# A change to a kernel

A Trainium2 kernel in raw Bass. Each change is traced through the code before it is run; then its result is given, and at the end why.

## The inputs

From the reference program:

~~~python
kernel_name = 'mk_prb_d2_jaxref_r8_1374e3'
~~~

The reference program's inputs, by name, type and shape:

~~~text
L0_attn_x: float32 [32, 256, 128]
L0_attn_W_qkv: float32 [128, 384]
L0_attn_W_out: float32 [128, 128]
L0_ffn_router_w: float32 [64, 128]
L0_ffn_e_bias: float32 [64]
L0_ffn_Wg: float32 [64, 128, 64]
L0_ffn_Wu: float32 [64, 128, 64]
L0_ffn_Wd: float32 [64, 64, 128]
L0_ffn_SWg: float32 [128, 128]
L0_ffn_SWu: float32 [128, 128]
L0_ffn_SWd: float32 [128, 128]
L1_attn_Wq: float32 [128, 128]
L1_attn_bq: float32 [128]
L1_attn_Wk: float32 [128, 128]
L1_attn_bk: float32 [128]
L1_attn_Wv: float32 [128, 128]
L1_attn_bv: float32 [128]
L1_attn_Wm1: float32 [256, 128]
L1_attn_bm1: float32 [128]
L1_attn_Wm2: float32 [128, 128]
L1_attn_bm2: float32 [128]
L1_attn_Wo: float32 [256, 128]
L1_attn_bo: float32 [128]
L1_ffn_gate_w: float32 [8, 128]
L1_ffn_w1: float32 [8, 256, 128]
L1_ffn_w2: float32 [8, 128, 256]
L1_ffn_w3: float32 [8, 256, 128]
~~~

## The kernel

This version passes the check below. Parts that the changes do not touch are left out, as marked.

~~~python
from contextlib import ExitStack
import concourse.bass as bass
import numpy as np
from concourse import mybir
FP32 = mybir.dt.float32
FP32R = mybir.dt.float32r
INT32 = mybir.dt.int32
ALU = mybir.AluOpType
ACT = mybir.ActivationFunctionType
AX = mybir.AxisListType.X
P = 128
SEQ = 256
TOKENS = 32 * SEQ
CHUNK = 512
ROWS = CHUNK // P
SEQS = CHUNK // SEQ
CHUNKS = TOKENS // CHUNK
HEADS, HEAD = 16, 8
ROPE_BASE = 500000.0
EXPERTS0, FF0, GROUPS0, TOP_GROUPS0, TOP0, SCALE0 = 64, 64, 8, 4, 8, 2.5
EXPERTS1, FF1, TOP1 = 8, 256, 2
WINDOW, TOP_KEYS = 4, 8
# ... lines 23 to 26 left out
FAR = -1.0e30
CHOSEN = -5.0e29
EPS_LN, EPS_DEN, EPS_W = 1e-5, 1e-6, 1e-20
KEYS = [(0, P), (P, SEQ)]
KEYCOLS = P + SEQ
STAGES_W = 10
DOWN_PART = 11
RING = 4
LAG = 3
TILES_UNDER_XS, TILES_UNDER_XST, TILES_UNDER_WEIGHTS = 9, 15, 27
HBUFS = 4
COEF_TILES = 4
COEF_RING = 3
COEF_LOADS = PAIRS0 // COEF_TILES
TILES = CHUNKS * TILES0
SPARSE = CHUNKS - 1
SPARE1 = EXPERTS1 - 1
BLOCKS1 = TOP1 * SPARSE + SPARE1
REGION = SPARSE * CHUNK
SLOTS = EXPERTS1 * REGION + SPARE1 * CHUNK
SPARSE_UNITS = BLOCKS1 * HALVES1
UNITS1 = SPARSE_UNITS + PARTS1
STEPS = TILES + UNITS1 + 8
ROW1 = P + 2
COMBINE = UNITS1 - 3
COMBINED = STEPS - TILES - COMBINE
KEY0 = 1 << 17
BUFS1 = 5
XPLACES = 8
XBUFS = 3
YRING = 7
SPLITS = TILES0 + PARTS1
ATTENTION0 = [(1, "keys0"), (2, "values0"), (2, "k_rope"), (5, "q"), (6, "q_cos"), (6, "q_swap"), (7, "q_sin"), (8, "q_min"),
              (12, "feat_exp"), (13, "q_feat"), (14, "k_feat"), (16, "kvsum"), (17, "kvmask"), (19, "num0"), (20, "num1"), (20, "mix0"),
              (24, "mix1"), (26, "mixT")]
FINISH0 = [(3, "yT"), (4, "y_add")]
ROUTE0 = [(0, "stats0"), (2, "norm0"), (4, "xT0"), (5, "x_lo0"), (8, "logit0"), (10, "score_exp"), (12, "sigmoid0"), (14, "sigmoid1"),
          (18, "choice"), (18, "pair4"), (19, "pair2"), (20, "pair1"), (21, "gtop"), (22, "gstrike"), (23, "groups"), (24, "top8"),
          (25, "strike"), (26, "weigh"), (28, "coefT")]
ROUTE0_SECOND = [(at + 2 if at < 10 else at + 1 if at < 14 else at, what) for at, what in ROUTE0]
ROUTE1 = [(5, "stats1"), (7, "norm1"), (8, "xT1"), (9, "x_lo1"), (10, "vl0"), (10, "vl1"), (11, "top1"), (12, "gate_exp"), (23, "softmax"), (30, "select"),
          (31, "prefix"), (39, "rank"), (40, "key"), (41, "first2"), (42, "slot"), (43, "send0"), (45, "send1"), (47, "send2"), (48, "send3"),
          (49, "send4"), (51, "send5"), (53, "send6"), (54, "send7")]
ROUTE1_LAST = [(5, "stats1"), (7, "norm1"), (8, "xT1"), (9, "x_lo1"), (10, "vl0"), (10, "vl1"), (11, "top1"), (12, "gate_exp"), (14, "softmax"), (15, "select"),
               (16, "prefix"), (17, "rank"), (18, "key"), (19, "first2"), (20, "slot"), (20, "table"), (21, "send0"), (21, "send1"), (22, "send2"), (22, "send3"),
               (23, "send4"), (23, "send5"), (24, "send6"), (24, "send7")]
ROUTE1_DENSE = [(5, "stats1"), (7, "norm1"), (8, "xT1"), (9, "x_lo1"), (10, "vl0"), (10, "vl1"), (11, "top1"), (12, "gate_exp"), (23, "softmax"), (28, "select"),
                (30, "gates"), (33, "gatesT")]
ATTENTION1 = [(10, "q1"), (11, "v1"), (12, "s0"), (13, "s0_mask"), (13, "s1"), (14, "s1_mask"), (15, "top"), (16, "strike0"), (17, "strike1"),
              (18, "attend_exp"), (21, "sum0"), (22, "sum1"), (23, "p0"), (23, "near"), (24, "p1"), (24, "self"), (25, "add1"), (26, "hear1"), (26, "mixa"),
              (26, "add2"), (27, "hear2"), (27, "mixa_add"), (27, "add3"), (28, "hear3"), (28, "add4"), (29, "hear4"), (32, "mixl"), (32, "mixl_add")]
ATTENTION1_UNITS = [(at if what == "v1" else at + 2, what) for at, what in ATTENTION1]
PREP1 = [(28, "w1"), (29, "fold"), (30, "fold_lo"), (31, "zero")]
FIRST_ROWS = [(-5, "xsT", 0), (-4, "xs_lo", 0), (-3, "xsT", 1), (-2, "xs_lo", 1)]
PROLOGUE = ["stats0", "norm0", "split", "split", "xT0", "split", "x_lo0", "split", "logit0", "split", "score_exp", "split", "gate0", "gate1",
            "sigmoid0", "sigmoid1", "choice", "pair4", "pair2", "pair1", "gtop", "gstrike", "groups", "top8", "strike", "weigh", "keys0",
            "coefT", "up0", "up1", "values0", "split", "split", "k_rope", "q", "q_cos", "split", "q_swap", "split"]
TILES_FIRST = 2
SPLITS_BEFORE = PROLOGUE.count("split")
SPLITS_FROM = 4
SPLITS_BEHIND = [[g - SPLITS_FROM + SPLITS_BEFORE] * (SPLITS_FROM <= g < TILES0 + SPLITS_FROM - SPLITS_BEFORE) +
                 [TILES0 + g // 2] * (g % 2 == 0 and g < 2 * PARTS1) for g in range(TILES0)]
SPLIT_ORDER = list(range(SPLITS_BEFORE)) + [part for parts in SPLITS_BEHIND for part in parts]
EARLY0 = [(1, "q_sin"), (1, "q_min"), (5, "feat_exp"), (7, "q_feat"), (8, "k_feat"), (10, "kvsum"), (11, "kvmask"), (12, "num0"), (13, "num1"), (13, "mix0"),
          (14, "mix1"), (16, "mixT")]
TAKES = {"xT0": "x_lo0", "logit0": "score_exp", "coefT": "coefT", "keys0": "keys0", "values0": "values0",
         "q": "q_cos", "q_swap": "q_sin", "kvsum": "kvmask", "num0": "mix0", "num1": "mix1", "mixT": "mixT", "yT": "y_add", "fold": "fold_lo",
         "xT1": "x_lo1", "vl0": "v1", "vl1": "v1", "rank": "key", "q1": "q1", "s0": "s0_mask", "s1": "s1_mask", "p0": "p0",
         "p1": "p1", "near": "near", "self": "add4", "mixa": "mixa_add", "mixl": "mixl_add", "xsT": "xs_lo", "ysT": "ys",
         "gatesT": "gatesT"}
def make_plan():
    plan = [[] for _ in range(STEPS)]
    prologue = []
    n = 0
    for what in PROLOGUE:
        if what == "split":
            prologue.append((what, n))
            n += 1
        else:
            prologue.append((what, 0))
    for g in range(TILES):
        c, j = divmod(g, TILES0)
        steps = [(FINISH0, c - 1)] if c > 0 else []
        steps += [(ATTENTION0 if c > 0 else EARLY0, c)]
        steps += [(ROUTE0 if c > 0 else ROUTE0_SECOND, c + 1)] if c + 1 < CHUNKS else []
        steps += [(ROUTE1 if c < SPARSE else ROUTE1_LAST, c - 1), (ATTENTION1, c - 1)] if c > 0 else [(PREP1, 0)]
        plan[g] += [(what, c - 2) for at, what in ROUTE1 if at == j + TILES0 and c > 1]
        plan[g] += [(what, key) for table, key in steps for at, what in table if at == j]
        if c == 0:
            plan[g] += [("split", SPLIT_ORDER.index(part)) for part in SPLITS_BEHIND[j]]
    for at, what, key in FIRST_ROWS:
        plan[TILES + at].append((what, key))
    for u, steps in enumerate(plan[TILES:]):
        t, f = divmod(u, HALVES1)
        if f == 0 and 3 <= t < BLOCKS1 + 3:
            steps += [("ys", t - 3)] + [(f"put{r}", t - 3) for r in range(ROWS)]
        if t + 2 < BLOCKS1:
            steps.append(("xs_lo" if f else "xsT", t + 2))
        if f == 1 and 2 <= t < BLOCKS1 + 2:
            steps.append(("ysT", t - 2))
        steps += [(what, CHUNKS - 1) for table in (FINISH0, ROUTE1_DENSE, ATTENTION1_UNITS) for at, what in table if at == u]
        steps += [("combine", c) for c in range(COMBINED) if u == COMBINE + c]
        steps += [(what, BLOCKS1) for at, what in ((3, "ysT"), (4, "last")) if u == UNITS1 - 1 + at]
    used, count, held, free = {}, [0, 0, 0], {}, [0, 1, 2]
    for g, steps in enumerate([prologue] + plan):
        for what, key in steps:
# ... lines 133 to 140 left out
def build_program(nc, x, ffn_w, att0_w, att0_f, att0_c, e_bias, att1_w, att1_f, att1_b, att1_c, common_c, out):
    ctx = ExitStack()
    with ctx:
        def sb(name, shape, dtype=FP32, within=ctx):
            return within.enter_context(nc.sbuf_tensor(name, [P] + list(shape), dtype))
        def sem(name):
            return ctx.enter_context(nc.semaphore(name))
        def dram(name, shape, dtype=FP32):
            return nc.dram_tensor(name, tuple(shape), dtype, kind="Internal").ap()
        slots_x = dram("slots_x", [SLOTS, ROW1])
        y_kept = dram("y_kept", [TOP1 * TOKENS + BLOCKS1 * CHUNK, P])
        x1_kept = dram("x1_kept", [CHUNKS, P, CHUNK])
        coef_kept = dram("coef_kept", [CHUNKS, EXPERTS0, CHUNK])
# ... lines 154 to 167 left out
        k_low = mix_a
        common = sb("common", [3 * P + 8 + 16 + 64 + BLOCKS1 + ROWS])
        ident, neg_before, neg_ones = common[:, 0:P], common[:, P:2 * P], common[:, 2 * P:3 * P]
        region0, steps16, upto8, numbers, row_of = (common[:, 3 * P + a:3 * P + b] for a, b in (
            (0, 8), (8, 24), (24, 88), (88, 88 + BLOCKS1), (88 + BLOCKS1, 88 + BLOCKS1 + ROWS)))
        w_out = sb("w_out", [P])
        stats = sb("stats", [2, ROWS, 6])
# ... lines 175 to 199 left out
        g_top = sb("g_top", [ROWS, 8])
        g_four = sb("g_four", [ROWS, 8])
        g_m = sb("g_m", [ROWS, GROUPS0])
        best0 = sb("best0", [ROWS, 8])
        wsum0 = sb("wsum0", [ROWS])
        causal = sb("causal", [KEYCOLS])
        w1 = sb("w1", [2, 3 * P], FP32R)
        w_vl = sb("w_vl", [P + EXPERTS1 + 2])
        w_local = sb("w_local", [P])
        b1 = sb("b1", [6])
        b_q, b_k, b_v, b_m1, b_m2, b_o = (b1[:, n:n + 1] for n in range(6))
        b_qk, b_qb = b_q, b_k
        q_key_bias = sb("q_key_bias", [ROWS])
        best1 = sb("best1", [ROWS, 8])
        top_neg = sb("top_neg", [ROWS])
        psum1 = sb("psum1", [ROWS])
        gate = sb("gate", [ROWS, EXPERTS1])
        gtop = sb("gtop", [ROWS, 8])
        gtwo = sb("gtwo", [ROWS, 8])
        gleft = sb("gleft", [ROWS, EXPERTS1])
        gsel = sb("gsel", [ROWS + 1, EXPERTS1])
        gsum = sb("gsum", [ROWS])
        gbefore = sb("gbefore", [ROWS + 1, EXPERTS1])
        left = sb("left", [EXPERTS1])
        gkey = sb("gkey", [ROWS, EXPERTS1])
        gkeys = sb("gkeys", [ROWS, 8])
        gmatch = sb("gmatch", [ROWS, TOP1, EXPERTS1])
        gw = sb("gw", [ROWS, TOP1])
        slot_of = sb("slot_of", [ROWS, TOP1], INT32)
        counted = sb("counted", [EXPERTS1, 16])
        tiles_e = sb("tiles_e", [EXPERTS1])
        upto = sb("upto", [EXPERTS1, EXPERTS1])
        ends = sb("ends", [EXPERTS1])
        past = sb("past", [BLOCKS1, EXPERTS1])
        expert_of = sb("expert_of", [BLOCKS1])
        begins = sb("begins", [BLOCKS1])
        y_to = sb("y_to", [XPLACES, ROWS], INT32)
        y_past = sb("y_past", [ROWS])
        y_row = sb("y_row", [XPLACES, ROWS])
        block_row = sb("block_row", [BLOCKS1], INT32)
        block_w = sb("block_w", [BLOCKS1], INT32)
        early = ExitStack()
        w_raw = sb("w_raw", [STAGES_W, 2, P], within=early)
        w_split = sb("w_split", [2, 2, 2, P], FP32R, within=early)
        raw1 = sb("raw1", [4 * P + EXPERTS1], within=early)
        f1 = sb("f1", [4 * P], within=early)
        w_m2T, w_ol, w_og, w_kT = (f1[:, n * P:(n + 1) * P] for n in range(4))
        early.close()
        qT = sb("qT", [CHUNK])
        kT = sb("kT", [CHUNK])
        v1 = sb("v1", [CHUNK])
        scores = sb("scores", [SEQS, KEYCOLS])
        rest = sb("rest", [SEQS, KEYCOLS])
        near = sb("near", [SEQS, WINDOW + SEQ])
        msg = sb("msg", [3, CHUNK])
        ffn0 = ExitStack()
        w_gu = sb("w_gu", [TILES0, 2, 2, P], FP32R, within=ffn0)
        w_dn = sb("w_dn", [TILES0, P], within=ffn0)
        ffn0.close()
        at_rows = ExitStack()
        xs = sb("xs", [XPLACES, ROWS, ROW1], within=at_rows)
        xsT = sb("xsT", [XBUFS, 2, CHUNK], FP32R, within=at_rows)
        at_rows.close()
        y_back = sb("y_back", [XPLACES * ROWS * ROW1 + XBUFS * 2 * CHUNK])[:, 0:YRING * TOP1 * CHUNK].rearrange("p (b k n) -> p b k n", b=YRING, k=TOP1)
        w_block = sb("w_block", [BUFS1, HALVES1, 2, 2, P], FP32R)
        w_down = sb("w_down", [BUFS1, HALVES1, P])
        ys = sb("ys", [BUFS1, ROWS, P])
        x1_back = sb("x1_back", [SPARSE - 6, CHUNK])
        raw0 = silu_h[:, :, :].rearrange("p a b -> p (a b)")[:, 0:2 * P]
        def bank(name):
            return ctx.enter_context(nc.psum_tensor(name, [P, CHUNK], FP32))
        ps_gate = [bank("ps_gate0"), bank("ps_gate1")]
        ps_up = [bank("ps_up0"), bank("ps_up1")]
# ... lines 273 to 281 left out
        sent = [sem("sent0"), sem("sent1")]
        wb_in, wd_in = ([sem(f"{n}{b}") for b in range(BUFS1)] for n in ("wb_in", "wd_in"))
        xs_in, landed = ([sem(f"{n}{b}") for b in range(XPLACES)] for n in ("xs_in", "landed"))
        y_in = [sem(f"y_in{n}") for n in range(YRING)]
        pe_gate, pe_up, pe_down, pe_mix = (sem(n) for n in ("pe_gate", "pe_up", "pe_down", "pe_mix"))
# ... lines 287 to 305 left out
        dve_add, act_msg, pool_heard = (sem(n) for n in ("dve_add", "act_msg", "pool_heard"))
        act_xshi, dve_y_row, pool_y_to, dve_out, dve_last = (sem(n) for n in ("act_xshi", "dve_y_row", "pool_y_to", "dve_out", "dve_last"))
        dve_own = sem("dve_own")
        prologue, plan, used = make_plan()
        def done(what, key):
            b, n = used[what, key]
            return side_done[b], n + 1
        def read(what, key):
            b, n = used[what, key]
            return side_read[b], n + 1
        def wait_bank(eng, what, key):
            b, n = used[what, key]
            if n > 0:
                eng.wait_ge(side_read[b], n)
            return ps_side[b]
        def side_bank(what, key):
            return ps_side[used[what, key][0]]
        def f32(ap):
            return ap.bitcast(FP32)
        def seqs(ap):
            return ap.rearrange("p (s t) -> p s t", s=SEQS)
        def sent_all(eng, c):
            eng.wait_ge(sent[c % 2], 16 * TOP1 * ROWS * (c // 2 + 1))
        def x1_at(c):
            if c < SPARSE - 6:
                return x1_back[:, c]
            if c < SPARSE - 2:
                return coef_b[:, 2, c - SPARSE + 6]
            return (kf, qf)[c - SPARSE + 2][:, :]
        def pair(s):
            return range(2 * s, 2 * s + 2)
        def by_row(ap):
            return ap.rearrange("p (r e) -> p r e", r=ROWS)
        def flat(ap):
            return ap.rearrange("p r d -> p (r d)")
        def tile_of(g):
            return divmod(g, TILES0)
        def scaled_before(g):
            if g >= TILES:
                return CHUNKS * PAIRS0 + max(g - TILES - SPARSE_UNITS, 0)
            c, j = tile_of(g)
            return c * PAIRS0 + j
        def dense(g):
            return TILES + SPARSE_UNITS <= g < TILES + UNITS1
        def scaled(g):
            return dense(g) or g < TILES and g % TILES0 < PAIRS0
# ... lines 352 to 357 left out
        def sync(eng):
            def load_weights(n):
                eng.dma_start(w_raw[:, n % STAGES_W], ffn_w[SPLIT_ORDER[n], :, 0:2 * P].rearrange("p (k d) -> p k d", k=2)).then_inc(w_in[n % STAGES_W], 16)
            def load_x(c):
                eng.dma_start(xres[:, c % RING], x_rows[c]).then_inc(x_in[c % RING], 16)
            def clear(c):
                if c == 0:
                    eng.wait_ge(pool_clear, 2)
                    eng.dma_start(slots_x[EXPERTS1 * REGION:].rearrange("(p m r) d -> p m (r d)", p=P, m=SPARE1),
                                  flat(empty).unsqueeze(1).to_broadcast([P, SPARE1, ROWS * ROW1])).then_inc(zero_out, 16)
                rows = slots_x[0:EXPERTS1 * REGION].rearrange("(e c p r) d -> c p e (r d)", e=EXPERTS1, c=SPARSE, p=P)[c]
                eng.wait_ge(zero_out, 16 * (c + 1))
                eng.dma_start(rows, flat(empty).unsqueeze(1).to_broadcast([P, EXPERTS1, ROWS * ROW1])).then_inc(zero_out, 16)
# ... lines 371 to 379 left out
            def load_down(n):
                these = slice(n * DOWN_PART, (n + 1) * DOWN_PART)
                eng.dma_start(w_dn[:, these], ffn_w[these, :, 2 * P:].rearrange("n p d -> p n d")).then_inc(w_dn_in[n], 16)
            def load_rest(n):
                if n == 1:
# ... lines 385 to 400 left out
            def keep_coef(c):
                eng.wait_ge(*read("coefT", c))
                eng.dma_start(coef_kept[c], coefT[0:EXPERTS0, :]).then_inc(coef_out, 16)
                eng.wait_ge(coef_out, 16 * (c + 1))
            def load_coef_tile(k):
                rows = coef_kept[0].rearrange("(t h) n -> h t n", h=2)
                for h in range(2):
                    eng.dma_start(coef_b[h * FF0:(h + 1) * FF0, 0, k], rows[h, k].partition_broadcast(FF0)).then_inc(coef_first[k], 16)
# ... lines 409 to 431 left out
            def keep_x1(c):
                eng.wait_ge(*read("mixl", c))
                eng.dma_start(x1_kept[c], flat(xres[:, c % RING])).then_inc(x1_out, 16)
            def load_x1(c):
                eng.dma_start(x1_at(c), x1_kept[c]).then_inc(x1_in, 16)
            def load_y(c):
                if c >= YRING:
                    eng.wait_ge(dve_out, c - YRING + 1)
                eng.dma_start(y_back[:, c % YRING], y_rows[c]).then_inc(y_in[c % YRING], 16)
            def store_out(c):
                eng.wait_ge(dve_out, c + 1)
                eng.dma_start(out_rows[c], x1_at(c).rearrange("p (r d) -> p r d", r=ROWS)).then_inc(stored, 16)
# ... lines 444 to 471 left out
            for t in range(BLOCKS1 + EXPERTS1 - BUFS1):
# ... lines 473 to 484 left out
                if t == 20:
                    eng.wait_ge(gates_out, 16)
                    for q in range(2):
                        eng.dma_start(coef_b[:, q], gates_kept[q * COEF_TILES:(q + 1) * COEF_TILES].partition_broadcast(P)).then_inc(gates_in, 16)
            eng.wait_ge(pe_up, TILES + SPARSE_UNITS)
            for b in range(XPLACES):
                eng.wait_ge(landed[b], 16 * ROWS * len(range(b, BLOCKS1, XPLACES)))
            for c in range(YRING):
                load_y(c)
# ... lines 494 to 501 left out
        def load_coef(eng, c, k):
            q = c * COEF_LOADS + k
            if q >= COEF_RING:
                eng.wait_ge(dve_h, COEF_TILES * (q - COEF_RING + 1))
            rows = coef_kept[c].rearrange("(t h) n -> h t n", h=2)
            for h in range(2):
                eng.dma_start(coef_b[h * FF0:(h + 1) * FF0, q % COEF_RING],
                              rows[h, k * COEF_TILES:(k + 1) * COEF_TILES].partition_broadcast(FF0)).then_inc(coef_in[q % COEF_RING], 16)
        def load_rows(eng, t):
            if t >= XPLACES:
                eng.wait_ge(*read("ysT", t - XPLACES))
            row = eng.value_load(block_row[0:1, t:t + 1], min_val=0, max_val=SLOTS - CHUNK)
            eng.dma_start(flat(xs[:, t % XPLACES]), slots_x[bass.ds(row, CHUNK)].rearrange("(p r) d -> p (r d)", p=P)).then_inc(xs_in[t % XPLACES], 16)
        def load_weights1(eng, t):
            if t >= BUFS1:
                eng.wait_ge(pe_down, TILES + HALVES1 * (t - BUFS1 + 1))
            if t < BLOCKS1:
                part = eng.value_load(block_w[0:1, t:t + 1], min_val=0, max_val=PARTS1 - HALVES1)
                mine = bass.ds(part, HALVES1)
            else:
                mine = slice(HALVES1 * (t - BLOCKS1), HALVES1 * (t - BLOCKS1 + 1))
            eng.dma_start(f32(w_block[:, t % BUFS1]).rearrange("p h a b d -> p h (a b d)"),
                          w_kept[mine].rearrange("h p d -> p h d")).then_inc(wb_in[t % BUFS1], 16)
            eng.dma_start(w_down[:, t % BUFS1], ffn1_w[mine, :, 2 * P:].rearrange("h p d -> p h d")).then_inc(wd_in[t % BUFS1], 16)
        def tensor(eng):
            def mm3(dst, w, m, start=True, stop=True):
                eng.matmul(dst, w[0], m[0], start=start, stop=False)
                eng.matmul(dst, w[1], m[0], start=False, stop=False)
                return eng.matmul(dst, w[0], m[1], start=False, stop=stop)
            def halves(key):
                return xnT[:, key % 2, 0], xnT[:, key % 2, 1]
            def halves1():
                return xnT1[:, 0], xnT1[:, 1]
            def w0_part(lo, hi):
                return w0[:, 0, lo:hi], w0[:, 1, lo:hi]
            def w1_part(n):
                return w1[:, 0, n * P:(n + 1) * P], w1[:, 1, n * P:(n + 1) * P]
            def transposes(ps, rows, n=ROWS):
                for r in range(n):
                    ins = eng.transpose(ps[:, r * P:(r + 1) * P], rows[:, r * P:(r + 1) * P], ident)
                return ins
            def first_products(g):
                c, j = tile_of(g)
                gu = w_gu[:, j]
                eng.wait_ge(*read("xT0", c))
                if c == 0:
                    eng.wait_ge(pool_wlo, SPLIT_ORDER.index(j) + 1)
                if g >= 2:
                    eng.wait_ge(act_silu, g - 1)
                mm3(ps_gate[g % 2][:, :], (gu[:, 0, 0], gu[:, 0, 1]), halves(c)).then_inc(pe_gate)
                if g >= 2:
                    eng.wait_ge(dve_h1, g - 1)
                mm3(ps_up[g % 2][:, :], (gu[:, 1, 0], gu[:, 1, 1]), halves(c)).then_inc(pe_up)
            def h_ready(g):
                if scaled(g):
                    eng.wait_ge(dve_h, scaled_before(g) + 1)
                else:
                    eng.wait_ge(dve_h1, g + 1)
# ... lines 560 to 572 left out
            def first_of_unit(u):
# ... lines 574 to 579 left out
                else:
                    xt = xsT[:, t % XBUFS, 0], xsT[:, t % XBUFS, 1]
                    eng.wait_ge(*read("xsT", t))
                eng.wait_ge(wb_in[t % BUFS1], 16 * (t // BUFS1 + 1))
                eng.wait_ge(act_silu, g - 1)
                mm3(ps_gate[g % 2][:, :], (w[:, 0, 0], w[:, 0, 1]), xt).then_inc(pe_gate)
                eng.wait_ge(dve_h1, g - 1)
                mm3(ps_up[g % 2][:, :], (w[:, 1, 0], w[:, 1, 1]), xt).then_inc(pe_up)
            def last_of_unit(u):
                g = TILES + u
                t, f = divmod(u, HALVES1)
                h_ready(g)
                eng.wait_ge(wd_in[t % BUFS1], 16 * (t // BUFS1 + 1))
                first, last = (u == SPARSE_UNITS, u == UNITS1 - 1) if dense(g) else (f == 0, f == HALVES1 - 1)
                if first:
                    eng.wait_ge(act_y, CHUNKS + t)
                eng.matmul(ps_y[:, :], w_down[:, t % BUFS1, f], silu_h[:, g % HBUFS], start=first, stop=last).then_inc(pe_down)
            def step(what, key):
                if what in ("gate0", "gate1"):
# ... lines 599 to 685 left out
                elif what in ("s0", "s1"):
                    s = int(what[1])
                    eng.wait_ge(*read("q1", key))
                    eng.wait_ge(act_keys, key + 1)
                    for n, (at, width) in enumerate(KEYS):
# ... lines 691 to 701 left out
                elif what == "mixa":
                    eng.wait_ge(*read("vl0", key))
                    eng.wait_ge(*read("vl1", key))
                    eng.wait_ge(*read("p0", key))
                    eng.wait_ge(*read("p1", key))
                    for r, v, (s, k) in MIX1:
                        ins = eng.matmul(ps[:, r * P:(r + 1) * P], scores[:, s, k * P:(k + 1) * P], v1[:, v * P:(v + 1) * P],
# ... lines 709 to 715 left out
                elif what == "xsT":
                    eng.wait_ge(xs_in[key % XPLACES], 16 * (key // XPLACES + 1))
                    for r in range(ROWS):
                        ins = eng.transpose(ps[:, r * P:(r + 1) * P], xs[:, key % XPLACES, r, 0:P], ident)
# ... lines 720 to 741 left out
        def vector(eng):
            own = [0]
            def keep(ins):
                own[0] += 1
                ins.then_inc(dve_own)
            def wait_own():
                eng.wait_ge(dve_own, own[0])
# ... lines 749 to 761 left out
            def times_up(g):
                s = g % HBUFS
                eng.wait_ge(act_silu, g + 1)
                eng.wait_ge(pe_up, g + 1)
                eng.tensor_tensor(silu_h[:, s], ps_up[g % 2][:, :], silu_h[:, s], ALU.mult).then_inc(dve_h1)
            def layer_stats(layer, c):
                for r in range(ROWS):
                    ins = eng.bn_stats(stats[:, layer, r], xres[:, c % RING, r])
                keep(ins)
                wait_own()
                for r in range(ROWS):
                    ins = eng.bn_aggr(mean_var[:, layer, r], stats[:, layer, r])
                keep(ins)
                wait_own()
                eng.tensor_scalar(rstd[:, layer], mean_var[:, layer, :, 1], EPS_LN, None, ALU.add)
                eng.tensor_scalar(shift[:, layer], mean_var[:, layer, :, 0], -1.0, None, ALU.mult).then_inc(dve_var[layer])
            def step(what, key):
                c = key
# ... lines 780 to 952 left out
                elif what == "select":
# ... lines 954 to 963 left out
                    wait_own()
                    eng.tensor_scalar(gsel[:, 0:ROWS], gleft[:, :, :], CHOSEN, None, ALU.is_le).then_inc(dve_sel)
                elif what == "key":
                    ranks = side_bank("rank", c)[:, 0:ROWS * EXPERTS1].rearrange("p (r e) -> p r e", r=ROWS)
# ... lines 968 to 1009 left out
                elif what in ("s0_mask", "s1_mask"):
# ... lines 1011 to 1016 left out
                    if c > 0:
                        eng.wait_ge(*done("mixa", c - 1))
                    eng.wait_ge(dve_logit1, SEQS * (c + 1))
                    for r, (of, at, wd) in enumerate(place):
# ... lines 1021 to 1024 left out
                elif what == "top":
                    eng.wait_ge(*read("s0", c))
                    eng.wait_ge(*read("s1", c))
                    for r, (s, at, wd) in enumerate(place):
                        ins = eng.max(best1[:, r], scores[:, s, at:at + wd])
# ... lines 1030 to 1039 left out
                elif what in ("sum0", "sum1"):
# ... lines 1041 to 1045 left out
                    ins.then_inc(dve_sum)
                elif what in ("add1", "add2", "add3", "add4"):
                    k = int(what[3])
                    slot = 0 if k == 1 else 1 + k % 2
                    if k == 1:
                        eng.wait_ge(*done("self", c))
                        eng.wait_ge(*read("near", c))
                        if c > 0:
                            eng.wait_ge(*done("mixl", c - 1))
                    elif k == 4:
                        eng.wait_ge(pool_heard, 3 * c + 1)
                    elif c > 0:
                        eng.wait_ge(pool_heard, 3 * c)
                    ins = eng.tensor_tensor(seqs(msg[:, slot]), seqs(side_bank("self", c)[:, :]), near[:, :, WINDOW - k:WINDOW - k + SEQ], ALU.add)
                    ins.then_inc(read("self", c)[0] if k == WINDOW else dve_add)
                elif what == "mixa_add":
                    ps = side_bank("mixa", c)
                    eng.wait_ge(dve_sum, SEQS * (c + 1))
                    keep(eng.reciprocal(psum1[:, :], psum1[:, :]))
                    eng.wait_ge(*done("mixa", c))
                    wait_own()
                    for r in range(ROWS):
                        ins = eng.scalar_tensor_tensor(xres[:, c % RING, r], ps[:, r * P:(r + 1) * P], psum1[:, r:r + 1], xres[:, c % RING, r],
                                                       ALU.mult, ALU.add)
                    ins.then_inc(read("mixa", c)[0])
                elif what == "mixl_add":
                    eng.wait_ge(*done("mixl", c))
                    eng.wait_ge(*read("mixa", c))
                    eng.tensor_tensor(flat(xres[:, c % RING]), side_bank("mixl", c)[:, :], flat(xres[:, c % RING]), ALU.add).then_inc(read("mixl", c)[0])
                elif what == "table":
                    by_block = [P, BLOCKS1, EXPERTS1]
                    eng.wait_ge(*read("rank", SPARSE - 1))
                    keep(eng.tensor_tensor(left[:, :], region0, left[:, :], ALU.subtract))
# ... lines 1079 to 1082 left out
                    keep(eng.tensor_reduce(tiles_e[:, :], counted[:, :, :], axis=AX, op=ALU.add))
                    wait_own()
                    keep(eng.tensor_tensor(upto[:, :, :], tiles_e[:, :].unsqueeze(1).to_broadcast([P, EXPERTS1, EXPERTS1]),
                                           upto8.rearrange("p (e f) -> p e f", e=EXPERTS1), ALU.mult))
                    wait_own()
                    keep(eng.tensor_reduce(ends[:, :], upto[:, :, :], axis=AX, op=ALU.add))
                    wait_own()
                    keep(eng.tensor_tensor(past[:, :, :], numbers.unsqueeze(2).to_broadcast(by_block), ends[:, :].unsqueeze(1).to_broadcast(by_block), ALU.is_ge))
                    wait_own()
                    keep(eng.tensor_reduce(expert_of[:, :], past[:, :, :], axis=AX, op=ALU.add))
                    wait_own()
                    keep(eng.tensor_tensor(past[:, :, :], past[:, :, :], tiles_e[:, :].unsqueeze(1).to_broadcast(by_block), ALU.mult))
                    wait_own()
                    keep(eng.tensor_reduce(begins[:, :], past[:, :, :], axis=AX, op=ALU.add))
                    eng.tensor_scalar(block_w[:, :], expert_of[:, :], float(EXPERTS1 - 1), float(HALVES1), ALU.min, ALU.mult)
                    wait_own()
                    keep(eng.tensor_tensor(begins[:, :], numbers, begins[:, :], ALU.subtract))
                    wait_own()
                    keep(eng.scalar_tensor_tensor(begins[:, :], expert_of[:, :], float(REGION // CHUNK), begins[:, :], ALU.mult, ALU.add))
                    wait_own()
                    eng.tensor_scalar(block_row[:, :], begins[:, :], float(CHUNK), None, ALU.mult).then_inc(dve_table)
                elif what == "combine":
                    combine(c)
                elif what == "last":
                    eng.wait_ge(*done("ysT", key))
                    eng.wait_ge(*read("mixl", CHUNKS - 1))
                    mine = flat(xres[:, (CHUNKS - 1) % RING])
                    eng.tensor_tensor(mine, side_bank("ysT", key)[:, :], mine, ALU.add).then_inc(dve_last)
                elif what == "xs_lo":
                    eng.wait_ge(act_xshi, key + 1)
                    eng.tensor_tensor(xsT[:, key % XBUFS, 1], side_bank("xsT", key)[:, :], f32(xsT[:, key % XBUFS, 0]), ALU.subtract).then_inc(
                        read("xsT", key)[0])
                    eng.wait_ge(xs_in[key % XPLACES], 16 * (key // XPLACES + 1))
                    if key > 0:
                        eng.wait_ge(dve_y_row, key)
                    if key >= XPLACES:
                        eng.wait_ge(pool_y_to, (key - XPLACES) // 2 + 1)
                    to = xs[:, key % XPLACES, :, P + 1]
                    keep(eng.tensor_scalar(y_past[:, :], to, float(TOP1 * TOKENS), float(key * CHUNK), ALU.is_ge, ALU.mult))
                    wait_own()
                    eng.tensor_tensor(y_row[:, key % XPLACES], to, y_past[:, :], ALU.add).then_inc(dve_y_row)
                elif what == "ys":
                    eng.wait_ge(*done("ysT", key))
                    if key >= BUFS1:
                        eng.wait_ge(landed[(key - BUFS1) % XPLACES], 16 * ROWS * ((key - BUFS1) // XPLACES + 1))
                    eng.tensor_tensor(ys[:, key % BUFS1], side_bank("ysT", key)[:, :].rearrange("p (r d) -> p r d", r=ROWS),
                                      xs[:, key % XPLACES, :, P].unsqueeze(2).to_broadcast([P, ROWS, P]), ALU.mult).then_inc(read("ysT", key)[0])
            def combine(c):
                if c == 0:
                    eng.wait_ge(x1_in, 16 * SPARSE)
                eng.wait_ge(y_in[c % YRING], 16 * (c // YRING + 1))
                keep(eng.tensor_tensor(x1_at(c), y_back[:, c % YRING, 0], x1_at(c), ALU.add))
                wait_own()
                eng.tensor_tensor(x1_at(c), y_back[:, c % YRING, 1], x1_at(c), ALU.add).then_inc(dve_out)
            eng.memset(minus_half[:, :], -0.5)
            eng.memset(g_four[:, :, :], -FAR)
            eng.memset(gtwo[:, :, :], -FAR)
            eng.memset(gsel[:, :, :], 0.0)
            eng.memset(v0[:, :, P:], 1.0).then_inc(dve_const)
            for n, (what, key) in enumerate(prologue):
                step(what, key)
                if n == 0:
                    eng.wait_ge(act_w0, 1)
                    eng.tensor_tensor(w0[:, 1], raw0, f32(w0[:, 0]), ALU.subtract).then_inc(dve_w0)
            for g in range(STEPS):
                if g >= 1:
                    times_coef(g - 1)
                if TILES_FIRST <= g < TILES + UNITS1:
                    times_up(g)
                for what, key in plan[g]:
                    step(what, key)
            for c in range(COMBINED, SPARSE):
                combine(c)
        def scalar(eng):
            def silu(g):
                s = g % HBUFS
                if g >= HBUFS:
                    eng.wait_ge(pe_down, g - HBUFS + 1)
                else:
                    eng.wait_ge(dve_w0, 1)
                eng.wait_ge(pe_gate, g + 1)
                eng.activation(silu_h[:, s], ps_gate[g % 2][:, :], ACT.Silu).then_inc(act_silu)
            def y_out(c):
                if c > 0:
                    eng.wait_ge(*done("yT", c - 1))
                eng.wait_ge(pe_down, (c + 1) * TILES0)
                eng.copy(yT[:, :], ps_y[:, :]).then_inc(act_y)
            def ys_out_of_bank(t):
                eng.wait_ge(*(done("ysT", t - 1) if t > 0 else done("yT", CHUNKS - 1)))
                eng.wait_ge(pe_down, TILES + (HALVES1 * (t + 1) if t < BLOCKS1 else UNITS1))
                eng.activation(yT[:, :], ps_y[:, :], ACT.Identity, bias=b_o).then_inc(act_y)
            def layer_norm(layer, c):
                rows = rows0[:, :].rearrange("p (r d) -> p r d", r=ROWS) if layer == 0 else rows1[:, c % 2, :, 0:P]
                eng.wait_ge(pool_rstd[layer], 2 * (c + 1))
                for r in range(ROWS):
                    ins = eng.activation(rows[:, r], xres[:, c % RING, r], ACT.Identity, bias=shift[:, layer, r:r + 1],
                                         scale=rstd[:, layer, r:r + 1])
                ins.then_inc(act_norm[layer])
            def step(what, key):
# ... lines 1182 to 1184 left out
                elif what == "split":
# ... lines 1186 to 1189 left out
                    if part < TILES0:
                        eng.copy(w_gu[:, part, :, 0], raw).then_inc(act_whi)
                    else:
                        k = part - TILES0
                        if k >= 2:
# ... lines 1195 to 1214 left out
                elif what == "xT1":
# ... lines 1216 to 1223 left out
                    else:
                        eng.wait_ge(*done("s1", c - 1))
                    eng.copy(kT[:, :], side_bank("xT1", c)[:, :]).then_inc(act_keys)
                elif what == "score_exp":
# ... lines 1228 to 1270 left out
                elif what == "q1":
                    eng.wait_ge(*done("q1", c))
                    if c == 0:
                        eng.wait_ge(*read("fold", 0))
                    eng.activation(qT[:, :], side_bank("q1", c)[:, :], ACT.Identity, bias=b_qk).then_inc(read("q1", c)[0])
                elif what == "attend_exp":
                    eng.wait_ge(dve_strike1, SEQS * (c + 1))
# ... lines 1278 to 1281 left out
                elif what == "v1":
                    eng.wait_ge(dve_logit1, SEQS * (c + 1))
                    if c > 0:
                        eng.wait_ge(*done("mixa", c - 1))
                    for s in range(SEQS):
                        values = side_bank(f"vl{s}", c)[:, 0:2 * (P + EXPERTS1 + 2)].rearrange("p (r n) -> p r n", r=2)[:, :, 0:P]
                        eng.wait_ge(*done(f"vl{s}", c))
                        eng.copy(v1[:, s * SEQ:(s + 1) * SEQ].rearrange("p (r d) -> p r d", r=2), values).then_inc(read(f"vl{s}", c)[0])
                elif what in ("p0", "p1"):
                    eng.wait_ge(*done(what, c))
                    eng.copy(scores[:, int(what[1])], side_bank(what, c)[:, 0:KEYCOLS]).then_inc(read(what, c)[0])
                elif what == "near":
                    eng.wait_ge(*done("near", c))
                    eng.wait_ge(pool_zero, 1)
                    eng.copy(near[:, :, WINDOW:], seqs(side_bank("near", c)[:, :])).then_inc(read("near", c)[0])
                elif what in ("hear1", "hear2", "hear3", "hear4"):
                    k = int(what[4])
# ... lines 1299 to 1316 left out
            for g in range(STEPS):
                u = g - LAG - TILES
                if 0 <= g - LAG < TILES and (g - LAG + 1) % TILES0 == 0:
                    y_out((g - LAG + 1) // TILES0 - 1)
                if TILES_FIRST <= g < TILES + UNITS1:
                    silu(g)
                if 0 <= u < SPARSE_UNITS and u % HALVES1 == HALVES1 - 1:
                    ys_out_of_bank(u // HALVES1)
                elif u == UNITS1 - 1:
                    ys_out_of_bank(BLOCKS1)
                for what, key in plan[g]:
                    step(what, key)
        def gpsimd(eng):
            def step(what, key, g=0):
                c = key
                if what == "split":
# ... lines 1333 to 1335 left out
                    if SPLIT_ORDER[n] < TILES0:
                        gu = w_gu[:, SPLIT_ORDER[n]]
                        eng.tensor_tensor(gu[:, :, 1], raw, f32(gu[:, :, 0]), ALU.subtract).then_inc(pool_wlo)
                    else:
                        part = w_split[:, (SPLIT_ORDER[n] - TILES0) % 2]
                        eng.tensor_tensor(part[:, :, 1], raw, f32(part[:, :, 0]), ALU.subtract).then_inc(pool_wlo)
                elif what in ("stats0", "stats1"):
                    layer = int(what[5])
                    if layer == 0 and c == 0:
                        eng.wait_ge(dve_const, 1)
                    eng.wait_ge(dve_var[layer], c + 1)
                    eng.tensor_tensor(rstd[:, layer], rstd[:, layer], minus_half[:, :], ALU.pow).then_inc(pool_rstd[layer])
                    eng.wait_ge(pool_rstd[layer], 2 * c + 1)
                    eng.tensor_tensor(shift[:, layer], shift[:, layer], rstd[:, layer], ALU.mult).then_inc(pool_rstd[layer])
                elif what == "k_rope":
                    eng.wait_ge(*read("keys0", c))
                    eng.tensor_tensor(kf[:, :], kf[:, :], tmp0[:, :], ALU.add).then_inc(pool_krope)
                elif what == "q_swap":
                    eng.wait_ge(pool_krope, c + 1)
                    if c > 0:
                        eng.wait_ge(pe_mix, c)
                    eng.tensor_scalar(k_low[:, :], kf[:, :], 0.0, None, ALU.min).then_inc(pool_kmin)
                elif what == "q_sin":
                    eng.wait_ge(*read("q", c))
                    eng.wait_ge(*read("q_swap", c))
                    eng.tensor_tensor(qf[:, :], qf[:, :], tmp0[:, :], ALU.add).then_inc(pool_qrope)
                elif what == "q_min":
                    eng.wait_ge(pool_qrope, c + 1)
                    eng.tensor_scalar(tmp0[:, :], qf[:, :], 0.0, None, ALU.min).then_inc(pool_qmin)
                elif what == "q_feat":
                    eng.wait_ge(act_qrelu, c + 1)
                    eng.tensor_tensor(qf[:, :], qf[:, :], tmp0[:, :], ALU.add).then_inc(pool_qfeat)
                elif what == "prefix":
                    eng.wait_ge(dve_sel, c + 1)
                    if c > 0:
                        eng.wait_ge(*done("rank", c - 1))
                    else:
                        eng.memset(gbefore[:, 0], 0.0).then_inc(pool_before)
                    if c > 0:
                        eng.sem_inc(pool_before, 1)
                    for r in range(ROWS):
                        if r == 0:
                            eng.tensor_copy(gbefore[:, 1], gsel[:, 0]).then_inc(pool_before)
                        else:
                            eng.wait_ge(pool_before, (ROWS + 1) * c + r + 1)
                            eng.tensor_tensor(gbefore[:, r + 1], gbefore[:, r], gsel[:, r], ALU.add).then_inc(pool_before)
                elif what.startswith("put"):
                    r = int(what[3])
                    if r == 0 and c % 2 == 0:
                        n = min(2, BLOCKS1 - c)
                        eng.wait_ge(dve_y_row, c + n)
                        these = slice(c % XPLACES, c % XPLACES + n)
                        eng.tensor_copy(y_to[:, these], y_row[:, these]).then_inc(pool_y_to)
                        eng.wait_ge(pool_y_to, c // 2 + 1)
                    if r == 0:
                        eng.wait_ge(*read("ysT", c))
                    eng.indirect_dma_start(y_kept, bass.IndirectOffsetOnAxis(y_to[:, c % XPLACES, r:r + 1], 0), ys[:, c % BUFS1, r], None).then_inc(landed[c % XPLACES], 16)
                elif what == "zero":
                    eng.wait_ge(*done("fold", 0))
                    for k in range(2):
                        eng.wait_ge(w_kept_out[k], 16 * PARTS1 // 2)
                    eng.memset(near[:, :, 0:WINDOW], 0.0).then_inc(pool_zero)
                elif what.startswith("send"):
                    k, r = divmod(int(what[4]), ROWS)
                    if r == 0:
                        eng.wait_ge(dve_gw, c + 1)
                        eng.wait_ge(act_norm[1], c + 1)
                        if k > 0:
                            eng.wait_ge(sent[c % 2], 16 * ROWS * (TOP1 * (c // 2) + k))
                        eng.tensor_copy(rows1[:, c % 2, :, P], gw[:, :, k])
                        eng.tensor_scalar(rows1[:, c % 2, :, P + 1], row_of, float(k * TOKENS + c * CHUNK), None, ALU.add).then_inc(pool_mark)
                        eng.wait_ge(dve_slot, c + 1)
                        eng.wait_ge(zero_out, 16 * (c + 2))
                        eng.wait_ge(pool_mark, TOP1 * c + k + 1)
                    eng.wait_ge(pe_gate, g + 1)
                    eng.indirect_dma_start(slots_x, bass.IndirectOffsetOnAxis(slot_of[:, r, k:k + 1], 0), rows1[:, c % 2, r], None).then_inc(sent[c % 2], 16)
                elif what in ("hear2", "hear3", "hear4"):
                    k = int(what[4])
                    eng.wait_ge(act_msg, WINDOW * c + k)
                    if k > 2:
                        eng.wait_ge(pool_heard, 3 * c + k - 2)
                    eng.tensor_tensor(msg[:, 0], msg[:, 0], msg[:, 1 + k % 2], ALU.add).then_inc(pool_heard)
            eng.memset(empty[:, :, :], 0.0).then_inc(pool_clear)
            for n, (what, key) in enumerate(prologue):
                step(what, key)
                if n == 0:
                    eng.wait_ge(common_in, 16)
                    eng.wait_ge(pool_clear, 1)
                    eng.tensor_scalar(empty[:, :, P + 1], row_of, float(TOP1 * TOKENS), None, ALU.add).then_inc(pool_clear)
            for g in range(STEPS):
                for what, key in plan[g]:
                    step(what, key, g)
        block = ctx.enter_context(nc.Block())
        @block.sync
        def _(eng):
            sync(eng)
        @block.tensor
        def _(eng):
            tensor(eng)
        @block.vector
        def _(eng):
            vector(eng)
        @block.scalar
        def _(eng):
            scalar(eng)
        @block.gpsimd
        def _(eng):
            gpsimd(eng)
def shape_constants():
    ident = np.eye(P, dtype=np.float32)
    neg_before = -(np.arange(P)[:, None] < np.arange(P)[None, :]).astype(np.float32)
    neg_ones = -np.ones((P, P), np.float32)
    region0 = KEY0 - REGION * np.arange(EXPERTS1)
    steps16 = CHUNK * np.arange(16)
    upto8 = (np.arange(EXPERTS1)[None, :] <= np.arange(EXPERTS1)[:, None]).reshape(-1)
    small = np.concatenate([region0, steps16, upto8, np.arange(BLOCKS1)]).astype(np.float32)
    common = np.concatenate([ident, neg_before, neg_ones, np.broadcast_to(small, (P, small.size)),
                             ROWS * np.arange(P)[:, None] + np.arange(ROWS)[None, :]], 1)
    head = np.arange(P) // HEAD
    same_head = (head[:, None] == head[None, :]).astype(np.float32)
    inv_freq = (np.float32(1.0) / np.float32(ROPE_BASE) ** (np.arange(0, HEAD, 2, dtype=np.float32) / np.float32(HEAD))).astype(np.float32)
    freqs = np.arange(SEQ, dtype=np.float32)[:, None] * inv_freq[None, :]
    angle = np.tile(np.concatenate([freqs, freqs], 1), (1, HEADS))
    cos, sin = np.cos(angle), np.sin(angle)
    sign = np.where(np.arange(P) % HEAD < HEAD // 2, -1.0, 1.0).astype(np.float32)
    sin = sin * sign[None, :]
    scale = np.float32(HEAD ** -0.5)
    by_row = lambda t: t.reshape(2, P, P).transpose(1, 0, 2).reshape(P, SEQ)
    att0 = np.concatenate([same_head, cos.T * scale, sin.T * scale, by_row(cos), by_row(sin),
                           (head[:, None] == np.arange(HEADS)[None, :]).astype(np.float32)], 1)
    tri = np.where(np.arange(P)[None, :] > np.arange(P)[:, None], FAR, 0.0)
    att1 = np.concatenate([tri, np.zeros((P, P)), tri], 1)
    return tuple(np.ascontiguousarray(t.astype(np.float32)) for t in (common, att0, att1))
def kernel(**inputs):
# ... lines 1470 to 1475 left out
    def paired(w):
        return w.reshape(pairs, 2, P, FF0).transpose(0, 2, 1, 3).reshape(pairs, P, P)
    tiles0 = cat([paired(a["L0_ffn_Wg"]), paired(a["L0_ffn_Wu"]), a["L0_ffn_Wd"].reshape(pairs, P, P)], 2)
    shared = cat([a["L0_ffn_SWg"], a["L0_ffn_SWu"], a["L0_ffn_SWd"]], 1)[None]
    def halves(w):
        return w.reshape(PARTS1, P, P).transpose(0, 2, 1)
# ... lines 1482 to 1498 left out
    args = [nc.dram_tensor(f"in_{k}", v.shape, mybir.dt.from_np(v.dtype), kind="ExternalInput").ap() for k, v in arrays.items()]
    out = nc.dram_tensor("out", (TOKENS, P), FP32, kind="ExternalOutput").ap()
# ... lines 1501 to 1504 left out
~~~

## The check

Each version is built for the chip and then run in the instruction-level simulator with its race detector on. The run must end, and the outputs must be finite and agree with the reference within bounds. A version can fail by a data race, a semaphore race, a deadlock, NaN or inf, wrong values, a read of memory that it has not written, or a refusal by the build. The simulator fills memory that was never written with NaN and refuses most reads of bytes that still belong to an earlier tile.

## Change 1, to the kernel above

~~~diff
--- before.py
+++ after.py
@@ -75,7 +75,10 @@
 ATTENTION1 = [(10, "q1"), (11, "v1"), (12, "s0"), (13, "s0_mask"), (13, "s1"), (14, "s1_mask"), (15, "top"), (16, "strike0"), (17, "strike1"),
               (18, "attend_exp"), (21, "sum0"), (22, "sum1"), (23, "p0"), (23, "near"), (24, "p1"), (24, "self"), (25, "add1"), (26, "hear1"), (26, "mixa"),
               (26, "add2"), (27, "hear2"), (27, "mixa_add"), (27, "add3"), (28, "hear3"), (28, "add4"), (29, "hear4"), (32, "mixl"), (32, "mixl_add")]
-ATTENTION1_UNITS = [(at if what == "v1" else at + 2, what) for at, what in ATTENTION1]
+ATTENTION1_UNITS = [(11, "v1")] + [(SPARSE_UNITS + at, what) for at, what in (
+    (3, "q1"), (3, "near"), (4, "s0"), (5, "s0_mask"), (5, "s1"), (5, "self"), (6, "s1_mask"), (6, "add1"), (7, "top"), (7, "hear1"), (8, "strike0"),
+    (8, "add2"), (8, "hear2"), (9, "strike1"), (9, "add3"), (9, "hear3"), (10, "attend_exp"), (10, "add4"), (10, "hear4"), (11, "sum0"), (11, "sum1"),
+    (12, "p0"), (12, "p1"), (13, "mixa"), (14, "mixl"), (14, "mixa_add"), (15, "mixl_add"))]
 PREP1 = [(28, "w1"), (29, "fold"), (30, "fold_lo"), (31, "zero")]
 FIRST_ROWS = [(-5, "xsT", 0), (-4, "xs_lo", 0), (-3, "xsT", 1), (-2, "xs_lo", 1)]
 PROLOGUE = ["stats0", "norm0", "split", "split", "xT0", "split", "x_lo0", "split", "logit0", "split", "score_exp", "split", "gate0", "gate1",
@@ -233,7 +236,7 @@
         past = sb("past", [BLOCKS1, EXPERTS1])
         expert_of = sb("expert_of", [BLOCKS1])
         begins = sb("begins", [BLOCKS1])
-        y_to = sb("y_to", [XPLACES, ROWS], INT32)
+        y_to = sb("y_to", [2 * XPLACES, ROWS], INT32)
         y_past = sb("y_past", [ROWS])
         y_row = sb("y_row", [XPLACES, ROWS])
         block_row = sb("block_row", [BLOCKS1], INT32)
@@ -1116,7 +1119,7 @@
                     if key > 0:
                         eng.wait_ge(dve_y_row, key)
                     if key >= XPLACES:
-                        eng.wait_ge(pool_y_to, (key - XPLACES) // 2 + 1)
+                        eng.wait_ge(pool_y_to, (key - XPLACES) // 4 + 1)
                     to = xs[:, key % XPLACES, :, P + 1]
                     keep(eng.tensor_scalar(y_past[:, :], to, float(TOP1 * TOKENS), float(key * CHUNK), ALU.is_ge, ALU.mult))
                     wait_own()
@@ -1381,15 +1384,14 @@
                             eng.tensor_tensor(gbefore[:, r + 1], gbefore[:, r], gsel[:, r], ALU.add).then_inc(pool_before)
                 elif what.startswith("put"):
                     r = int(what[3])
-                    if r == 0 and c % 2 == 0:
-                        n = min(2, BLOCKS1 - c)
+                    if r == 0 and c % 4 == 0:
+                        n = min(4, BLOCKS1 - c)
                         eng.wait_ge(dve_y_row, c + n)
-                        these = slice(c % XPLACES, c % XPLACES + n)
-                        eng.tensor_copy(y_to[:, these], y_row[:, these]).then_inc(pool_y_to)
-                        eng.wait_ge(pool_y_to, c // 2 + 1)
+                        eng.tensor_copy(y_to[:, c % (2 * XPLACES):c % (2 * XPLACES) + n], y_row[:, c % XPLACES:c % XPLACES + n]).then_inc(pool_y_to)
+                        eng.wait_ge(pool_y_to, c // 4 + 1)
                     if r == 0:
                         eng.wait_ge(*read("ysT", c))
-                    eng.indirect_dma_start(y_kept, bass.IndirectOffsetOnAxis(y_to[:, c % XPLACES, r:r + 1], 0), ys[:, c % BUFS1, r], None).then_inc(landed[c % XPLACES], 16)
+                    eng.indirect_dma_start(y_kept, bass.IndirectOffsetOnAxis(y_to[:, c % (2 * XPLACES), r:r + 1], 0), ys[:, c % BUFS1, r], None).then_inc(landed[c % XPLACES], 16)
                 elif what == "zero":
                     eng.wait_ge(*done("fold", 0))
                     for k in range(2):
~~~

### Trace

1. Hunks in order.
- `ATTENTION1_UNITS`: for chunk 15, `v1` stays at unit 11; the other attention steps go to units `SPARSE_UNITS + 3..15`, with `near`, `self`, `add*` and `hear*` interleaved earlier among the score steps. Touches the three side banks, `qT`, `scores`, `near`, `msg`, `xres`.
- `y_to`: `[XPLACES, ROWS]` becomes `[2 * XPLACES, ROWS]`, INT32.
- `xs_lo`: the `pool_y_to` threshold uses `// 4`.
- `put`: groups of 4 instead of 2; the `tensor_copy` into `y_to` and the DMA offsets use `c % (2 * XPLACES)`.

2. Constants. CHUNKS = 16, SPARSE = 15, SPARE1 = 7, BLOCKS1 = 2*15+7 = 37. 256/128 gives HALVES1 = 2 and 8 experts give PARTS1 = 16, so SPARSE_UNITS = 74 and UNITS1 = 90. `STEPS` leaves units 0..97. The new steps sit at units 77..89, so all are placed. COMBINE = 87, so `combine` 0 starts at unit 87 and `last` is at unit 93.

3. Names in the new table against the old: q1, v1, s0, s0_mask, s1, s1_mask, top, strike0, strike1, attend_exp, sum0, sum1, p0, near, p1, self, add1..4, hear1..4, mixa, mixa_add, mixl, mixl_add. Each appears once; none is lost.

4. Do three side banks suffice? A release follows `TAKES`. At unit 75 `ysT` 35 is taken, and freed by `ys` 35 at 76. At 77 `ysT` 36 is held, then q1 and near each take and free a bank in one step. At 78 `ys` 36 comes first in the list and frees; s0 is held. At 79 s0_mask frees; s1 and self are held. At 80 s1_mask frees. Self stays alone until add4 at 84. At 86 p0 and p1 free themselves; at 87 mixa is held; at 88 mixl is held as well, then mixa_add frees; at 89 mixl_add frees. `ysT` 37 at 92 finds free banks. `xsT` ends at unit 68, since `t + 2 < BLOCKS1`. At most two are held; the allocator's own lines are left out, but no shortage arises.

5. Are the inputs of chunk 15 still alive at unit 77? `kT` is written at xT1 (unit 8) and `v1` at unit 11, and no later chunk rewrites them. `qT, kT, v1, scores, rest, near, msg` are allocated after `early.close()` and before `ffn0`, so `xs`, `xsT`, `y_back`, `w_block`, `x1_back` lie above them. `x1_at` reuses `coef_b`, `kf`, `qf`, none of which appears in a printed chunk-15 attention step. Alive.

6. Message order. add1 (80) waits `done("self")` and `read("near")`, from units 79 and 77. hear1 follows at 81; add2 and hear2 at 82, add3 and hear3 at 83, add4 and hear4 at 84. add2 and add3 wait `pool_heard` >= 45, reached with chunk 14. add4 waits `3 * c + 1` = 46, which is Pool's hear2 at 82, itself waiting `act_msg` >= 62. Slot 1 is written by add2 and again by add4 only after that wait. add1 writes slot 0 after `done("mixl", 14)`. Scalar's hear bodies are left out.

7. Does running the messages ahead of `top`, `strike` and `sum` collide? The printed buffers differ: `msg` and `near` against `scores`, `best1`, `psum1`. `near` for chunk 15 is written by Scalar after hear4 of chunk 14 in its queue. hear4's dependence on the final add is not printed, but that relation is the same in both versions.

8. Scores chain: strike1 at 83, attend_exp at 84 waits `dve_strike1` >= 32, sums at 85, p0 and p1 at 86, mixa at 87 waits `read` of p0 and p1. mixa_add (88) waits `dve_sum` >= 32 and `done("mixa")`. mixl is now issued before mixa_add, in its own bank; mixl_add waits `done("mixl")` and `read("mixa")`. Both vector adds into `xres` stay ordered by the second wait, since mixa_add makes that increment.

9. Could Vector stop in `combine(0)` at 87 while something it needs lies behind it? It waits `x1_in` >= 240 and `y_in[0]`. `load_y` follows `pe_up` >= 602 (unit 73) and all `landed` counts (puts up to unit 78). All those producers precede unit 87 on their queues; PE's dense units wait on earlier `dve_h` and `dve_h1`. A cycle would need Sync to wait on chunk 15's `mixl` before `load_y`. The printed `keep_x1` waits only its own chunk, but its call sites are left out, so a residual risk stays. `last` at 93 follows mixl_add at 89.

10. From key 2 on, xs_lo of key k is at unit 2k-3; put of c is at 2c+6. c = 0: n = 4, waits `dve_y_row` >= 4, given by xs_lo 3 at unit 3; copies `y_row` 0..3 to `y_to` 0..3; `pool_y_to` = 1. c = 20: n = 4, needs 24, given by xs_lo 23 at unit 43, before 46; `y_row` 4..7 to `y_to` 4..7; value 6. c = 36: n = 1, needs 37; `y_row` 4 to `y_to` 4; value 10. Slices never pass 8 or 16, and shapes match.

11. Can xs_lo overwrite a `y_row` still to be copied? Key 8 waits `pool_y_to` >= 1, covering blocks 0..3; key 11 also 1; key 12 waits 2, the copy at c = 4; key 36 waits 8, the copy of blocks 28..31. Each covers block key-8. As for a cycle: Pool at c = 4m needs xs_lo c+3, which needs value (4m-5)//4+1 = m-1, already incremented. `load_rows` for block c+3 waits `ysT` c-5, also earlier. No cycle.

12. Can the copy overwrite offsets a DMA still reads? Copy c = 16 replaces slots 0..3 of blocks 0..3. Before it, put 15 waited `read("ysT", 15)`, incremented by `ys` 15, behind Vector's `landed` wait for block 10 and, in order, those for blocks 0..9. The DMA rule in the Trainium skill makes a full completion count the proof of landing; the thresholds use `16 * ROWS`, all four DMAs. A later block on the same `landed` semaphore cannot fill the count: block key+3 is put only after `ys` key+3. At c = 32 blocks up to 26 have landed. Closed.

13. The new copy on Pool is SBUF to SBUF and its DMA use waits `pool_y_to` >= c // 4 + 1; for c = 1..3 the group's first put already waited. Growth is 8*4*4 = 128 bytes per partition; the total cannot be formed.

14. Forecast: banks, counts and offset reuse all close. The riskiest new access is the `y_to` write at c = 16, closed by the `landed` wait in `ys` reached through `eng.wait_ge(*read("ysT", c))`. What remains is an unseen Sync wait on the late `mixl`, which would hang, and unseen waits in PE and Scalar steps. A pass is the likelier outcome.

Verdict before the run: it passes the check (chance of passing: 80 in 100).

### Result

The version passed the check.

## Why change 1 passed

A near version failed with a data race:

~~~text
RaceCondition: Single-core race (core 0)
WRITE(y_to) without proper synchronization with prior op READ(y_to) that updates landed3 to 16, but this WRITE only waited on landed3 >= 0.
Prior Instruction I-24100 :  PL DMACopy out=[dt.float32@y_kept_set:[[128, 35328], [1, 128]]] in=[dt.float32@ys_set+1536:[[2560, 128], [1, 128]], dt.int32@y_to_set+12:[[32, 128], [1, 1]], R[Pool_last_index_24098]] queue=qPoolDynamic mode=Copy oob_is_err=True cce_op=AluOpType.bypass single_packet=False ant_dge_precooked=False  update:S[landed3]+=16
[cut]
~~~

From that version to this one:

~~~diff
--- before.py
+++ after.py
@@ -237,5 +237,5 @@
         expert_of = sb("expert_of", [BLOCKS1])
         begins = sb("begins", [BLOCKS1])
-        y_to = sb("y_to", [XPLACES, ROWS], INT32)
+        y_to = sb("y_to", [2 * XPLACES, ROWS], INT32)
         y_past = sb("y_past", [ROWS])
         y_row = sb("y_row", [XPLACES, ROWS])
@@ -1388,10 +1388,9 @@
                         n = min(4, BLOCKS1 - c)
                         eng.wait_ge(dve_y_row, c + n)
-                        these = slice(c % XPLACES, c % XPLACES + n)
-                        eng.tensor_copy(y_to[:, these], y_row[:, these]).then_inc(pool_y_to)
+                        eng.tensor_copy(y_to[:, c % (2 * XPLACES):c % (2 * XPLACES) + n], y_row[:, c % XPLACES:c % XPLACES + n]).then_inc(pool_y_to)
                         eng.wait_ge(pool_y_to, c // 4 + 1)
                     if r == 0:
                         eng.wait_ge(*read("ysT", c))
-                    eng.indirect_dma_start(y_kept, bass.IndirectOffsetOnAxis(y_to[:, c % XPLACES, r:r + 1], 0), ys[:, c % BUFS1, r], None).then_inc(landed[c % XPLACES], 16)
+                    eng.indirect_dma_start(y_kept, bass.IndirectOffsetOnAxis(y_to[:, c % (2 * XPLACES), r:r + 1], 0), ys[:, c % BUFS1, r], None).then_inc(landed[c % XPLACES], 16)
                 elif what == "zero":
                     eng.wait_ge(*done("fold", 0))
~~~

The riskiest place is the reuse of `y_to`: each `tensor_copy` writes up to four blocks' offsets, while earlier `indirect_dma_start` calls may still read theirs.

The near version kept 8 places. Its copy at c = 8 rewrote places 0..3. Of Pool's waits before it, the one that proved the most landings was `eng.wait_ge(*read("ysT", c))` for block 7; the `dve_y_row` wait just ahead of the copy needs only `xs_lo` 11, which Vector runs before `ys` 7. `ys` 7 had waited for `landed` of block 7 - 5 = 2, and earlier `ys` steps for blocks 0 and 1. Block 3 is awaited by `ys` 8, and Pool waits for that step only behind the copy. The message agrees: the read is `y_to_set+12` (place 3, row 0, in rows of 32), and the write "only waited on landed3 >= 0". That the write is the c = 8 copy is likely, as the message does not name it.

With `2 * XPLACES` places, places 0..3 are first rewritten at c = 16. By then `ys` 15 has waited for block 10. At c = 32 blocks 16..19 are replaced and landings are proved through block 26.

The passing kernel's groups of two were safe with 8 places: its copy at c = 8 replaced only blocks 0 and 1.

The deciding rule comes from the message, and the Trainium skill's DMA page points the same way: a DMA is finished only at its full completion count, so a compute write over what it reads must be ordered behind that completion, here by a wait on that count.

On a chip. No chip run of this version is shown, and a pass in the simulator leaves that open.

The trace in hindsight. The forecast was right. Step 12 decided it, with the same chain that fails in the near version: `ys` 15 proves landings through block 10 before the c = 16 copy. 

The pass settles, for the simulator, the doubts that rested on left-out lines: Sync's wait on the late `mixl` (step 9), the bank allocator (step 4), the hear bodies on Scalar (steps 6 and 7), and the space total (step 13). Step 7 closed partly on the relation being "the same in both versions", not on a printed wait. The trace did not test what 8 places would have done.

To carry over. When a ring of DMA offsets is refilled in larger groups, find for the last place in the group the completion wait that precedes the refill on the writing engine. Here four places per copy outran the proof by one block, until the ring was doubled.
